# A change to a kernel

A Trainium2 kernel in raw Bass. Each change is traced through the code before it is run; then its result is given, and at the end why.

## The inputs

From the reference program:

~~~python
kernel_name = 'mk_sandwich_d1_jaxref_r4_e6cff5'
~~~

The reference program's inputs, by name, type and shape:

~~~text
L0_attn_x: float32 [8, 2048, 256]
L0_attn_Wk: float32 [256, 256]
L0_attn_Wq: float32 [256, 256]
L0_attn_Wv: float32 [256, 256]
L0_attn_Wo: float32 [256, 256]
L0_attn_bo: float32 [256]
L0_ffn_W_r: float32 [256, 256]
L0_ffn_W_k: float32 [256, 256]
L0_ffn_W_v: float32 [256, 256]
L0_ffn_mu_r: float32 [256]
L0_ffn_mu_k: float32 [256]
~~~

## The kernel

This version passes the check below. Parts that the changes do not touch are left out, as marked.

~~~python
from contextlib import ExitStack
import concourse.bass as bass
from concourse import mybir
F32 = mybir.dt.float32
F16 = mybir.dt.float16
ALU = mybir.AluOpType
ACT = mybir.ActivationFunctionType
AX = mybir.AxisListType
P = 128
HALF = P // 2
def sandwich(nc, x, Wk, Wq, Wv, Wo, bo, W_r, W_k, W_v, mu_r, mu_k, out):
    B, L, A = x.shape
    H, HS, M, ITERS = 16, 16, 64, 6
    KB = A // P
    HB = H // KB
    PAIRS, PB = H // 2, H // 2 // KB
    CH = 512
    NC, NT = L // CH, CH // P
    DEN = L // M
    TM = P // DEN
    EPS = 1e-5
    QSCALE = HS ** -0.5
    assert HS * HB == P and M == HALF and NC == 4 and NT == 4
    ctx = ExitStack()
    with ctx:
        def sb(name, shape, dt=F32, c=ctx):
            return c.enter_context(nc.sbuf_tensor(name, shape, dt))
        def sem(name):
            return ctx.enter_context(nc.semaphore(name))
        bank = [ctx.enter_context(nc.psum_tensor(f"bank{i}", [P, 512], F32)) for i in range(2)]
        wide = [ctx.enter_context(nc.psum_tensor(f"wide{i}", [P, 1024], F32)) for i in range(2)]
        acc = [ctx.enter_context(nc.psum_tensor(f"acc{i}", [P, 512], F32)) for i in range(2)]
        lm_dram = nc.dram_tensor("landmarks", [B, P, 4 * KB * M], F16).ap()
        zt_dram = nc.dram_tensor("inverse", [B, P, PAIRS * M], F32).ap()
# ... lines 35 to 51 left out
        wkT = sb("wkT", [P, KB, A])
# ... lines 53 to 60 left out
        NCONST = 17
        NW = 7 + 1 + 2
        part1 = ctx.enter_context(ExitStack())
        GR = 4
        ROWS = range(GR)
        NTL = NC * NT
# ... lines 67 to 80 left out
        X = [sb(f"X{s}", [P, PAIRS, M], c=part1) for s in ROWS]
        XT = [sb(f"XT{s}", [P, PAIRS, M], c=part1) for s in ROWS]
# ... lines 83 to 90 left out
        XS, ZS, SS = 64.0, 16.0, 16.0
# ... lines 92 to 116 left out
        STATS = ([("st", 0), ("st", 1)] + [k for s in range(2, GR) for k in (("pw", s - 2), ("st", s))]
# ... lines 118 to 126 left out
        def pm(t):
            return t.rearrange("p (a m) -> p a m", a=PAIRS)
        def of(steps, i, *key):
            return i * len(steps) + steps.index(key) + 1
# ... lines 131 to 133 left out
        xin = [sb(f"xin{i}", [P, NT, A], c=part2) for i in range(2)]
# ... lines 135 to 140 left out
        vv = sb("vv", [P, L // P, A], c=part2)
# ... lines 142 to 163 left out
        x2T = [sb(f"x2T{i}", [P, KB, CH + 1], c=part2) for i in range(2)]
        dx = sb("dx", [P, KB, CH], c=part2)
        xrT = sb("xrT", [P, KB, CH], c=part2)
        xkT = sb("xkT", [P, KB, CH], c=part2)
        sg = sb("sg", [P, NT, A], c=part2)
        ka = sb("ka", [P, KB, CH], c=part2)
        ob = [sb(f"ob{i}", [P, NT, A], c=part2) for i in range(2)]
        held = {e: sem(f"held_{n}") for e, n in ((nc.sync.engine, "sp"), (nc.vector.engine, "dve"), (nc.gpsimd.engine, "pool"), (nc.tensor.engine, "pe"))}
        def hold(eng):
            eng.sem_inc(held[eng.engine], 1)
        class Norm:
            def __init__(self, name, copies=1):
                self.st = sb(name + "_st", [P, NT, 6], c=part2)
                self.mv = [sb(f"{name}_mv{i}", [P, NT, 2], c=part2) for i in range(copies)]
                self.ln = sb(name + "_ln", [P, NT], c=part2)
                self.rstd = [sb(f"{name}_rstd{i}", [P, NT], c=part2) for i in range(copies)]
                self.stats_made = sem(name + "_stats")
                self.mv_made = sem(name + "_mv")
                self.ln_made = sem(name + "_ln")
                self.rstd_made = sem(name + "_rstd")
                self.applied = sem(name + "_applied")
                self.copies = copies
            def stats(self, dve, src, g, c):
                dve.wait_ge(self.mv_made, g)
                for t in range(NT):
                    ins = nc.vector.bn_stats(self.st[:, t, :], src[:, t, :])
                ins.then_inc(self.stats_made, 1)
                dve.wait_ge(self.stats_made, g + 1)
                if not (isinstance(g, int) and g < self.copies):
                    dve.wait_ge(self.applied, g + 1 - self.copies)
                hold(dve)
                for t in range(NT):
                    ins = nc.vector.bn_aggr(self.mv[c % self.copies][:, t, :], self.st[:, t, :])
                ins.then_inc(self.mv_made, 1)
            def root(self, act, g, c):
                act.wait_ge(self.rstd_made, g)
                act.wait_ge(self.mv_made, g + 1)
                nc.scalar.activation(self.ln[:, :], self.mv[c % self.copies][:, :, 1], ACT.Ln,
                                     bias=EPS).then_inc(self.ln_made, 1)
                act.wait_ge(self.ln_made, g + 1)
                nc.scalar.activation(self.rstd[c % self.copies][:, :], self.ln[:, :], ACT.Exp,
                                     scale=-0.5).then_inc(self.rstd_made, 1)
            def apply(self, dve, dst, src, g, c):
                dve.wait_ge(self.rstd_made, g + 1)
                k = c % self.copies
                for t in range(NT):
                    ins = nc.vector.tensor_scalar(dst[:, t, :], src[:, t, :], self.mv[k][:, t, 0:1],
                                                  self.rstd[k][:, t:t + 1], ALU.subtract, ALU.mult)
                ins.then_inc(self.applied, 1)
        norm_x = Norm("norm_x", 2)
# ... lines 214 to 217 left out
        x_in = [sem(f"x_in{i}") for i in range(2)]
        xhat_read = sem("xhat_read")
        bank_full = [sem(f"bank{i}_full") for i in range(2)]
        bank_drained = [sem(f"bank{i}_drained") for i in range(2)]
        wide_full = [sem(f"wide{i}_full") for i in range(2)]
        wide_drained = [sem(f"wide{i}_drained") for i in range(2)]
        acc_full = [sem(f"acc{i}_full") for i in range(2)]
        acc_drained = [sem(f"acc{i}_drained") for i in range(2)]
# ... lines 226 to 246 left out
        carry = sem("carry")
        dx_made = sem("dx_made")
        xr_made = sem("xr_made")
        xk_scaled = sem("xk_scaled")
        xk_made = sem("xk_made")
# ... lines 252 to 258 left out
        NEXT = ("X", "XA", "R", "A", "B1", "B2", "C1", "C2", "M", "F")
        PRO = [("X", 0), ("X", 1), ("XA", 0), ("R", 0), ("XA", 1), ("A", 0), ("X", 2), ("B1", 0), ("R", 1),
               ("B2", 0), ("XA", 2), ("C1", 0), ("A", 1), ("C2", 0), ("X", 3), ("B1", 1), ("R", 2), ("B2", 1),
               ("XA", 3), ("C1", 1), ("A", 2), ("C2", 1), ("B1", 2), ("R", 3), ("B2", 2), ("C1", 2), ("A", 3),
               ("C2", 2), ("B1", 3), ("B2", 3), ("C1", 3), ("C2", 3), ("M", 0),
               ("F", 0), ("F", 1), ("F", 2), ("F", 3)]
        BODY = [("W", 0), ("D", 0), ("E", 0), ("V", 0), ("X", 0), ("H", 0), ("D", 1), ("O", 0), ("XA", 0),
                ("E", 1), ("OA", 0), ("R", 0), ("X", 1), ("N", 0), ("XA", 1), ("A", 0), ("B1", 0), ("H", 1),
                ("NA", 0), ("B2", 0), ("T", 0), ("D", 2), ("O", 1), ("C1", 0), ("R", 1), ("OA", 1), ("X", 2),
                ("G1", 0), ("C2", 0), ("E", 2), ("N", 1), ("XA", 2), ("A", 1), ("B1", 1), ("H", 2), ("NA", 1),
                ("B2", 1), ("G2", 0), ("T", 1), ("D", 3), ("O", 2), ("C1", 1), ("GA", 0), ("R", 2), ("OA", 2),
                ("X", 3), ("G1", 1), ("C2", 1), ("E", 3), ("N", 2), ("XA", 3), ("A", 2), ("B1", 2), ("H", 3),
                ("NA", 2), ("B2", 2), ("G2", 1), ("T", 2), ("O", 3), ("C1", 2), ("GA", 1), ("R", 3), ("OA", 3),
                ("A", 3), ("C2", 2), ("B1", 3), ("G1", 2), ("B2", 3), ("N", 3), ("C1", 3), ("NA", 3),
                ("C2", 3), ("M", 0), ("F", 0), ("T", 3), ("G2", 2), ("F", 1), ("GA", 2), ("G1", 3), ("F", 2),
                ("G2", 3), ("GA", 3), ("F", 3)]
        LAST = [k for k in BODY if k[0] not in NEXT]
        USES = {"X": (0, 0, 0), "R": (1, 0, 0), "A": (2, 0, 1), "B1": (0, 1, 0), "B2": (0, 1, 0), "C1": (0, 1, 0), "C2": (0, 1, 0), "M": (1, 0, 0),
                "F": (0, 2, 0), "W": (1, 0, 1), "V": (1, 0, 0), "D": (1, 0, 0), "E": (0, 2, 0), "H": (1, 0, 1),
                "O": (1, 0, 0), "N": (0, 0, 0), "XA": (0, 0, 0), "OA": (0, 0, 0), "NA": (0, 0, 0), "GA": (0, 0, 0),
                "T": (1, 0, 0), "G1": (2, 0, 0), "G2": (1, 0, 0)}
        class Use:
            def __init__(self, counts):
                self.bank, self.wide, self.acc = counts
        def uses(stages, start):
            at, n = {}, list(start)
            for key in stages:
                at[key] = Use(n)
                n = [a + b for a, b in zip(n, USES[key[0]])]
            return at, n
        _, pro_n = uses(PRO, (0, 0, 0))
        _, body_n = uses(BODY, (0, 0, 0))
        def part2_program(eng, stage):
            at, _ = uses(PRO, (0, 0, 0))
            for key in PRO:
                if key[0] in stage:
                    stage[key[0]](at, 0, key[1])
            with eng.Fori(0, B - 1) as b:
                base = [p + b * n for p, n in zip(pro_n, body_n)]
                at, _ = uses(BODY, base)
                for key in BODY:
                    if key[0] in stage:
                        stage[key[0]](at, b + 1 if key[0] in NEXT else b, key[1])
            base = [p + (B - 1) * n for p, n in zip(pro_n, body_n)]
            at, _ = uses(LAST, base)
            for key in LAST:
                if key[0] in stage:
                    stage[key[0]](at, B - 1, key[1])
        def older(b, c):
            return b * NC + max(c - 1, 0)
        @block.sync
        def _(sp):
# ... lines 311 to 340 left out
            sp.wait_ge(setup2, 6)
            def load_bd(dst, lo, key, b, done):
                n = 2 if lo else 1
                src = lm_dram[bass.ds(b, 1)].rearrange("a p (t w k m) -> p (a t) w k m", t=2, w=2, k=KB)
                for h in range(HB):
                    r = slice(h * HS, (h + 1) * HS)
                    for t in range(n):
                        sp.dma_start(dst[r, t, :, h, :], src[r, t, key, :, :]).then_inc(done, 16)
            def stage_X(at, b, c):
                if c == 0:
                    if not isinstance(b, int):
                        sp.wait_ge(m3_max, b)
                        hold(sp)
                    load_bd(kA_bd, False, 1, b, kA_bd_in)
                    if isinstance(b, int):
                        load_bd(q_bd, True, 0, b, q_bd_in)
                if not (isinstance(b, int) and c < 2):
                    sp.wait_ge(norm_x.applied, b * NC + c - 1)
                    hold(sp)
                src = x[bass.ds(b, 1), c * CH:(c + 1) * CH, :].rearrange("a (t p) n -> p (a t) n", p=P)
                sp.dma_start(xin[c % 2][:, :, :], src).then_inc(x_in[c % 2], 16)
            def stage_F(at, b, c):
                if c:
                    return
                if not isinstance(b, int):
                    sp.wait_ge(k_bd_free, b)
                    sp.wait_ge(zt_free, b)
                    hold(sp)
                load_bd(kE_bd, True, 1, b, kE_bd_in)
                sp.dma_start(zt[:, :, :].rearrange("p a m -> p (a m)"),
                             zt_dram[bass.ds(b, 1)].rearrange("a p n -> p (a n)")).then_inc(zt_in, 16)
            def stage_W(at, b, c):
                if not isinstance(b, int):
                    sp.wait_ge(q_bd_free, b + 1)
                    hold(sp)
                    load_bd(q_bd, True, 0, b + 1, q_bd_in)
            def stage_E(at, b, c):
                sp.wait_ge(xm_made, older(b, c))
                hold(sp)
                src = x[bass.ds(b, 1), c * CH:(c + 1) * CH, :].rearrange("a (t p) n -> p (a t) n", p=P)
                sp.dma_start(xres[c % 2][:, :, :], src).then_inc(res_in[c % 2], 16)
            def stage_GA(at, b, c):
                sp.wait_ge(fin_made, b * NC + c + 1)
                hold(sp)
                dst = out[bass.ds(b, 1), c * CH:(c + 1) * CH, :].rearrange("a (t p) n -> p (a t) n", p=P)
                sp.dma_start(dst, ob[c % 2][:, :, :]).then_inc(fin_out[c % 2], 16)
            part2_program(sp, {"X": stage_X, "F": stage_F, "W": stage_W, "E": stage_E, "GA": stage_GA})
            for i in range(2):
                sp.wait_ge(fin_out[i], 16 * B * NC // 2)
        @block.gpsimd
        def _(pool):
            g = nc.gpsimd
            g.memset(ident[:, :], 0.0).then_inc(const_made, 1)
# ... lines 394 to 397 left out
            g.memset(neg_sel[:, :, :], 0.0).then_inc(const_made, 1)
            pool.wait_ge(const_made, 6)
            g.affine_select(out=ident[:, :], in_=ident[:, :], compare_op=ALU.not_equal, fill=1.0, base=0,
                            pattern=[[-1, P]], channel_multiplier=1).then_inc(const_made, 1)
            o = M - TM
            g.affine_select(out=pool_w[:, :], in_=pool_w[:, :], compare_op=ALU.is_ge, fill=0.0, base=DEN * o,
                            pattern=[[-DEN, 2 * M - TM]], channel_multiplier=1).then_inc(const_made, 1)
            pool.wait_ge(const_made, 8)
            g.affine_select(out=pool_w[:, :], in_=pool_w[:, :], compare_op=ALU.is_ge, fill=0.0,
                            base=DEN - 1 - DEN * o, pattern=[[DEN, 2 * M - TM]],
                            channel_multiplier=-1).then_inc(const_made, 1)
            g.affine_select(out=head_mask[:, :], in_=head_mask[:, :], compare_op=ALU.is_ge, fill=0.0, base=0,
                            pattern=[[-HS, HB]], channel_multiplier=1).then_inc(const_made, 1)
            pool.wait_ge(const_made, 10)
            g.affine_select(out=head_mask[:, :], in_=head_mask[:, :], compare_op=ALU.is_ge, fill=0.0,
                            base=HS - 1, pattern=[[HS, HB]], channel_multiplier=-1).then_inc(const_made, 1)
# ... lines 414 to 424 left out
            g.memset(ones4[0:PB, :], 1.0).then_inc(const_made, 1)
            pool.wait_ge(const_made, 7)
            g.tensor_tensor(eye[:, :], ident[:, 0:M], ident[:, M:P], ALU.add).then_inc(const_made, 1)
            for s in ROWS:
                for t in (XT_bd, ST_bd, ZT_bd):
                    g.memset(t[s][:, :, :, :], 0.0).then_inc(p_zero, 1)
            pool.wait_ge(p_pe, len(pe_steps) * B // GR)
            pool.wait_ge(p_dve, len(dve_steps) * B // GR)
            pool.wait_ge(lm_out, 16 * B)
            pool.wait_ge(zt_out, 16 * B)
            g.memset(q_bd[:, :, :, :, :], 0.0).then_inc(setup2, 1)
            g.memset(kA_bd[:, :, :, :, :], 0.0).then_inc(setup2, 1)
# ... lines 437 to 439 left out
            g.memset(m1T[:, :], 0.0).then_inc(setup2, 1)
            def stage_OA(at, b, c):
                n = b * NC + c
                pool.wait_ge(res_in[c % 2], 16 * (b * 2 + c // 2 + 1))
                pool.wait_ge(norm_y.applied, n + 1)
                pool.wait_ge(fin_made, b * NC + max(c - 2, 0))
                g.tensor_tensor(xm[c % 3][:, :, :], yy[:, :, :], xres[c % 2][:, :, :],
                                ALU.add).then_inc(xm_made, 1)
            def stage_GA(at, b, c):
                pool.wait_ge(norm_f.applied, b * NC + c + 1)
                g.tensor_tensor(ob[c % 2][:, :, :], ob[c % 2][:, :, :], xm[c % 3][:, :, :],
                                ALU.add).then_inc(fin_made, 1)
            part2_program(pool, {"OA": stage_OA, "GA": stage_GA})
        @block.scalar
        def _(act):
            sc = nc.scalar
            nc.scalar.preload_act_table_set("natural_log_exp_and_others")
            for w, dst in enumerate([wrT, wkT, wvT]):
                act.wait_ge(wT_full, w + 1)
                sc.activation(dst[:, :, :], wide[w % 2][:, 0:KB * A].rearrange("p (k n) -> p k n", k=KB),
                              ACT.Copy).then_inc(wT_drained, 1)
            act.wait_ge(p_zero, 3 * GR)
            with act.Fori(0, B // GR) as i:
# ... lines 463 to 467 left out
                for s in ROWS:
                    act.wait_ge(p_pe, of(pe_steps, i, "lT", s))
                    sc.activation(xlT[s][:, :, :], pb[s][1][:, 0:KB * M].rearrange("p (k m) -> p k m", k=KB),
                                  ACT.Copy).then_inc(p_act, 1)
                for s in ROWS:
                    act.wait_ge(p_pe, of(pe_steps, i, "qk", s))
                    qk = pb[s][0][:, 0:2 * KB * M].rearrange("p (a k m) -> p a k m", a=2, k=KB)
                    sc.activation(qlT[s][:, 0, :, :], qk[:, 0, :, :], ACT.Copy, scale=QSCALE).then_inc(p_act, 1)
                    sc.activation(qlT[s][:, 1, :, :], qk[:, 1, :, :], ACT.Copy).then_inc(p_act, 1)
                    act.wait_ge(p_act, of(act_steps, i, "kl", s))
# ... lines 478 to 491 left out
                def high(name, it, s, dst, src, scale):
                    act.wait_ge(p_pe, of(pe_steps, i, name, it, s))
                    sc.activation(dst[s][:, :, 0, :], pm(src), ACT.Copy, scale=scale).then_inc(p_act, 1)
# ... lines 495 to 518 left out
            act.wait_ge(zt_out, 16 * B)
            def stage_X(at, b, c):
                if not (isinstance(b, int) and c < 2):
                    act.wait_ge(norm_x.applied, b * NC + c - 1)
                norm_x.root(act, b * NC + c, c)
            def stage_R(at, b, c):
                u, a = at["R", c].bank, at["R", c].acc
                for k in range(KB):
                    act.wait_ge(bank_full[k], u + 1)
                    sc.activation(xT[:, k, :], bank[k][:, :], ACT.Copy).then_inc(bank_drained[k], 1)
            def stage_A(at, b, c):
                u, a = at["A", c].bank, at["A", c].acc
                span = slice(c * CH, (c + 1) * CH)
                for k in range(KB):
                    act.wait_ge(bank_full[k], u + 1)
                    sc.activation(qh[:, k, span], bank[k][:, :], ACT.Copy, scale=QSCALE).then_inc(q_hi, 1)
                for k in range(KB):
                    act.wait_ge(acc_full[k], a + 1)
                    sc.activation(kh[:, k, span], acc[k][:, :], ACT.Copy).then_inc(k_hi, 1)
            def stage_F(at, b, c):
                u = at["F", 0].wide
                for t in range(c * NT, (c + 1) * NT):
                    act.wait_ge(wide_full[t % 2], u + t // 2 + 1)
                    if t >= 2:
                        act.wait_ge(e3_read, b * (NC * NT - 1) + t - 1)
                    sc.activation(e3[t % 2][:, :], wide[t % 2][:, :], ACT.Exp).then_inc(wide_drained[t % 2], 1)
            def stage_W(at, b, c):
                a = at["W", 0].acc
                act.wait_ge(acc_full[0], a + 1)
                sc.activation(uT[:, :], acc[0][:, 0:KB * P], ACT.Copy).then_inc(acc_drained[0], 1)
                act.wait_ge(acc_full[1], a + 1)
                sc.activation(rs3[:, :], acc[1][:, 0:256], ACT.Copy).then_inc(acc_drained[1], 1)
            def stage_V(at, b, c):
                u = at["V", 0].bank
                for j in range(2):
                    r = slice(j * HALF, (j + 1) * HALF)
                    act.wait_ge(bank_full[j], u + 1)
                    act.wait_ge(setup2, 6)
                    sc.activation(wbd[r, :, j, :], bank[j][r, 0:PAIRS * HS].rearrange("p (a d) -> p a d", a=PAIRS),
                                  ACT.Copy).then_inc(bank_drained[j], 1)
            def stage_D(at, b, c):
                u = at["D", c]
                for j in range(2):
                    act.wait_ge(bank_full[j], u.bank + 1)
                    sc.activation(m1T[0:H, j * 256:(j + 1) * 256], bank[j][0:H, 0:256],
                                  ACT.Copy).then_inc(bank_drained[j], 1)
            def stage_E(at, b, c):
                u = at["E", c]
                for j in range(PAIRS // 2):
                    act.wait_ge(wide_full[j % 2], u.wide + j // 2 + 1)
                    sc.activation(p1[:, 2 * j:2 * j + 2, :], wide[j % 2][:, :].rearrange("p (a n) -> p a n", a=2),
                                  ACT.Exp).then_inc(wide_drained[j % 2], 1)
            def stage_H(at, b, c):
                u, n = at["H", c].bank, b * NC + c
                for k in range(KB):
                    act.wait_ge(bank_full[k], u + 1)
                    act.wait_ge(acc_drained[k], at["H", c].acc)
                    sc.activation(rc[:, k, :], bank[k][:, :], ACT.Ln).then_inc(bank_drained[k], 1)
                    act.wait_ge(bank_drained[k], u + 1)
                    sc.activation(rc[:, k, :], rc[:, k, :], ACT.Exp, scale=-1.0).then_inc(rc_made, 1)
            def stage_O(at, b, c):
                u, n = at["O", c].bank, b * NC + c
                norm_y.root(act, n, c)
            def stage_N(at, b, c):
                norm_m.root(act, b * NC + c, c)
            def stage_T(at, b, c):
                u, n = at["T", c].bank, b * NC + c
                act.wait_ge(carry, n)
                act.wait_ge(xk_made, older(b, c))
                for k in range(KB):
                    act.wait_ge(bank_full[k], u + 1)
                    sc.activation(x2T[c % 2][:, k, 1:CH + 1], bank[k][:, :], ACT.Copy).then_inc(bank_drained[k], 1)
            def stage_G1(at, b, c):
                u, n = at["G1", c].bank, b * NC + c
                act.wait_ge(norm_f.stats_made, n)
                for j in range(2):
                    act.wait_ge(bank_full[j], u + 1)
                    sc.activation(sg[:, 2 * j:2 * j + 2, :], bank[j][:, :].rearrange("p (t n) -> p t n", t=2),
                                  ACT.Exp, scale=-1.0).then_inc(bank_drained[j], 1)
                for k in range(KB):
                    act.wait_ge(bank_full[k], u + 2)
                    sc.activation(ka[:, k, :], bank[k][:, :], ACT.Relu).then_inc(bank_drained[k], 1)
                for k in range(KB):
                    act.wait_ge(bank_drained[k], u + 2)
                ins = sc.activation(ka[:, :, :], ka[:, :, :], ACT.Square)
                ins.then_inc(ka_made, 1)
                for j in range(2):
                    act.wait_ge(bank_drained[j], u + 1)
                sc.activation(sg[:, :, :], sg[:, :, :], ACT.Ln, bias=1.0).then_inc(sg_ln, 1)
                act.wait_ge(sg_ln, n + 1)
                sc.activation(sg[:, :, :], sg[:, :, :], ACT.Exp, scale=-1.0).then_inc(sg_made, 1)
            def stage_G2(at, b, c):
                n = b * NC + c
                act.wait_ge(norm_f.applied, n)
                norm_f.root(act, n, c)
            part2_program(act, {"X": stage_X, "R": stage_R, "A": stage_A, "V": stage_V, "D": stage_D, "F": stage_F, "W": stage_W, "E": stage_E, "H": stage_H, "O": stage_O, "N": stage_N, "T": stage_T, "G1": stage_G1,
                                "G2": stage_G2})
        @block.vector
        def _(dve):
# ... lines 618 to 629 left out
                def done(*k):
                    dve.wait_ge(p_dve, of(dve_steps, i, *k))
# ... lines 632 to 683 left out
                def low(hi_key, dst, src, scale):
                    dve.wait_ge(p_act, of(act_steps, i, *hi_key))
                    v.scalar_tensor_tensor(out=dst[:, :, 1, :], in0=src, scalar=scale, in1=dst[:, :, 0, :],
                                           op0=ALU.mult, op1=ALU.subtract).then_inc(p_dve, 1)
                def blocks(lo_key, dst, src):
                    done(*lo_key)
                    for j in range(2):
                        r = slice(j * HALF, (j + 1) * HALF)
                        ins = v.tensor_copy(dst[r, :, :, j * M:(j + 1) * M], src[r, :, :, :])
                    ins.then_inc(p_dve, 1)
# ... lines 694 to 739 left out
            dve.wait_ge(zt_out, 16 * B)
            def stage_X(at, b, c):
                dve.wait_ge(x_in[c % 2], 16 * (b * 2 + c // 2 + 1))
                norm_x.stats(dve, xin[c % 2], b * NC + c, c)
            def stage_XA(at, b, c):
                if not (isinstance(b, int) and c < 2):
                    dve.wait_ge(xhat_read, b * NC + c - 1)
                norm_x.apply(dve, xhat[c % 2], xin[c % 2], b * NC + c, c)
            def stage_A(at, b, c):
                u, n = at["A", c], b * NC + c
                span = slice(c * CH, (c + 1) * CH)
                for k in range(KB):
                    dve.wait_ge(q_hi, n * KB + k + 1)
                    v.scalar_tensor_tensor(out=ql[:, k, span], in0=bank[k][:, :], scalar=QSCALE, in1=qh[:, k, span],
                                           op0=ALU.mult, op1=ALU.subtract).then_inc(bank_drained[k], 1)
                for k in range(KB):
                    dve.wait_ge(k_hi, n * KB + k + 1)
                    v.tensor_tensor(kl[:, k, span], acc[k][:, :], kh[:, k, span],
                                    ALU.subtract).then_inc(acc_drained[k], 1)
                for j in range(2):
                    dve.wait_ge(bank_full[j], u.bank + 2)
                    v.tensor_copy(vv[:, c * NT + 2 * j:c * NT + 2 * j + 2, :],
                                  bank[j][:, :].rearrange("p (t n) -> p t n", t=2)).then_inc(bank_drained[j], 1)
            def row_maxima(at, b, c, half):
                u = at[f"B{half + 1}", c]
                for j in (2 * half, 2 * half + 1):
                    dve.wait_ge(wide_full[j % 2], u.wide + 1)
                    v.tensor_reduce(m3[:, 2 * j:2 * j + 2, c], wide[j % 2][:, :].rearrange("p (a n) -> p a n", a=2),
                                    AX.X, ALU.max).then_inc(wide_drained[j % 2], 1)
            def token_maxima(at, b, c, half):
                u = at[f"C{half + 1}", c]
                for t in (2 * half, 2 * half + 1):
                    dve.wait_ge(wide_full[t % 2], u.wide + 1)
                    v.tensor_reduce(m1[:, c * NT + t, :], wide[t % 2][:, :].rearrange("p (h m) -> p h m", h=H),
                                    AX.X, ALU.max).then_inc(wide_drained[t % 2], 1)
            def stage_M(at, b, c):
                u = at["M", 0]
                dve.wait_ge(wide_drained[1], u.wide)
                v.tensor_reduce(m3m[:, :], m3[:, :, :], AX.X, ALU.max).then_inc(m3_max, 1)
                for k in range(KB):
                    dve.wait_ge(bank_full[k], u.bank + 1)
                    v.scalar_tensor_tensor(out=nmax[0:PB, k, :, :],
                                           in0=bank[k][0:PB, 0:P].unsqueeze(1).to_broadcast([PB, PB, P]), scalar=-1.0,
                                           in1=ident[0:PB, 0:PB].unsqueeze(2).to_broadcast([PB, PB, P]),
                                           op0=ALU.mult, op1=ALU.mult).then_inc(bank_drained[k], 1)
            def stage_W(at, b, c):
                u = at["W", 0].bank
                dve.wait_ge(bank_full[1], u + 1)
                v.reciprocal(rr3[:, :], bank[1][:, 0:PAIRS]).then_inc(bank_drained[1], 1)
                dve.wait_ge(bank_full[0], u + 1)
                dve.wait_ge(bank_drained[1], u + 1)
                for j in range(2):
                    r = slice(j * HALF, (j + 1) * HALF)
                    ins = v.tensor_tensor(un[r, :, :],
                                          bank[0][r, 0:KB * P].rearrange("p (a h d) -> p a h d", h=2, d=HS)[:, :, j, :],
                                          rr3[r, :].unsqueeze(2).to_broadcast([HALF, PAIRS, HS]), ALU.mult)
                ins.then_inc(bank_drained[0], 1)
            def stage_H(at, b, c):
                a, n = at["H", c].acc, b * NC + c
                for k in range(KB):
                    dve.wait_ge(acc_full[k], a + 1)
                    dve.wait_ge(rc_made, n * KB + k + 1)
                    v.tensor_tensor(oT[:, k, :], acc[k][:, :], rc[:, k, :], ALU.mult).then_inc(acc_drained[k], 1)
            def stage_O(at, b, c):
                u, n = at["O", c].bank, b * NC + c
                dve.wait_ge(xm_made, n)
                for j in range(2):
                    dve.wait_ge(bank_full[j], u + 1)
                    v.tensor_tensor(yy[:, 2 * j:2 * j + 2, :], bank[j][:, :].rearrange("p (t n) -> p t n", t=2),
                                    bo_all[:, :].unsqueeze(1).to_broadcast([P, 2, A]),
                                    ALU.add).then_inc(bank_drained[j], 1)
                for j in range(2):
                    dve.wait_ge(bank_drained[j], u + 1)
                norm_y.stats(dve, yy, n, c)
            def stage_OA(at, b, c):
                norm_y.apply(dve, yy, yy, b * NC + c, c)
            def stage_N(at, b, c):
                n = b * NC + c
                dve.wait_ge(xm_made, n + 1)
                norm_m.stats(dve, xm[c % 3], n, c)
            def stage_NA(at, b, c):
                dve.wait_ge(x2h_read, b * NC + c)
                norm_m.apply(dve, x2h, xm[c % 3], b * NC + c, c)
            def stage_T(at, b, c):
                u, n = at["T", c].bank, b * NC + c
                dve.wait_ge(xk_made, n)
                if c == 0:
                    v.memset(x2T[0][:, :, 0:1], 0.0).then_inc(carry, 1)
                else:
                    v.tensor_copy(x2T[c % 2][:, :, 0:1], x2T[(c + 1) % 2][:, :, CH:CH + 1]).then_inc(carry, 1)
                dve.wait_ge(carry, n + 1)
                for k in range(KB):
                    dve.wait_ge(bank_drained[k], u + 1)
                cur, prev = x2T[c % 2][:, :, 1:CH + 1], x2T[c % 2][:, :, 0:CH]
                v.tensor_tensor(dx[:, :, :], cur, prev, ALU.subtract).then_inc(dx_made, 1)
                dve.wait_ge(dx_made, n + 1)
                for w, dst, made in ((0, xrT, xr_made), (1, xkT, xk_made)):
                    for k in range(KB):
                        ins = v.scalar_tensor_tensor(out=dst[:, k, :], in0=dx[:, k, :], scalar=mu[:, w, k:k + 1],
                                                     in1=x2T[c % 2][:, k, 0:CH], op0=ALU.mult, op1=ALU.add)
                    ins.then_inc(made, 1)
            def stage_G2(at, b, c):
                u, n = at["G2", c].bank, b * NC + c
                dve.wait_ge(sg_made, n + 1)
                dve.wait_ge(fin_out[c % 2], 16 * (b * 2 + c // 2))
                for j in range(2):
                    dve.wait_ge(bank_full[j], u + 1)
                    v.tensor_tensor(ob[c % 2][:, 2 * j:2 * j + 2, :], bank[j][:, :].rearrange("p (t n) -> p t n", t=2),
                                    sg[:, 2 * j:2 * j + 2, :], ALU.mult).then_inc(bank_drained[j], 1)
                for j in range(2):
                    dve.wait_ge(bank_drained[j], u + 1)
                norm_f.stats(dve, ob[c % 2], n, c)
            def stage_GA(at, b, c):
                norm_f.apply(dve, ob[c % 2], ob[c % 2], b * NC + c, c)
            part2_program(dve, {"X": stage_X, "XA": stage_XA, "OA": stage_OA, "NA": stage_NA, "GA": stage_GA, "A": stage_A, "B1": lambda at, b, c: row_maxima(at, b, c, 0),
# ... lines 855 to 859 left out
        def _(pe):
# ... lines 861 to 873 left out
            def heads(dst, left, right, sem_value=None):
                for a in range(PAIRS):
                    for j in range(2):
                        r = slice(j * HALF, (j + 1) * HALF)
                        ins = mm(dst[r, a * M:(a + 1) * M], left[r, a, :], right(r, a), start=True, stop=True)
                return ins
            pe.wait_ge(eyes_made, 4)
            def product(dst, left, right, added=()):
                for a in range(PAIRS):
                    terms = [(l(a), r) for l, r in added]
                    terms += [(left[:, a, 0, :], right[:, a, 0, :]), (left[:, a, 0, :], right[:, a, 1, :]),
                              (left[:, a, 1, :], right[:, a, 0, :])]
                    for n, (l, r) in enumerate(terms):
                        ins = mm(dst[:, a * M:(a + 1) * M], l, r, start=(n == 0), stop=(n == len(terms) - 1))
                return ins
# ... lines 889 to 953 left out
            def stage_R(at, b, c):
                u, n = at["R", c], b * NC + c
                pe.wait_ge(norm_x.applied, n + 1)
                for k in range(KB):
                    pe.wait_ge(bank_drained[k], u.bank)
                    for t in range(NT):
                        ins = tr(bank[k][:, t * P:(t + 1) * P], xhat[c % 2][:, t, k * P:(k + 1) * P], ident[:, :])
                    ins.then_inc(bank_full[k], 1)
# ... lines 962 to 983 left out
            def row_maxima(at, b, c, half):
                u, a0 = at[f"B{half + 1}", c], at["A", c]
                span = slice(c * CH, (c + 1) * CH)
                for k in range(KB):
                    pe.wait_ge(acc_drained[k], a0.acc + 1)
                if c == 0:
                    pe.wait_ge(q_bd_in, 16 * 2 * HB * (b + 1))
                for j in (2 * half, 2 * half + 1):
                    pe.wait_ge(wide_drained[j % 2], u.wide)
                    for a in range(2):
                        k, q = (2 * j + a) // PB, (2 * j + a) % PB
                        ins = mm(wide[j % 2][:, a * CH:(a + 1) * CH],
                                 q_bd[:, 0, k, 2 * q:2 * q + 2, :].rearrange("p h m -> p (h m)"), kh[:, k, span],
                                 start=True, stop=True)
                    ins.then_inc(wide_full[j % 2], 1)
# ... lines 999 to 1011 left out
            def stage_M(at, b, c):
                u = at["M", 0]
                for j in range(2):
                    pe.wait_ge(bank_drained[j], u.bank)
                    pe.wait_ge(wide_drained[j], u.wide)
                    pe.wait_ge(acc_drained[j], u.acc)
                pe.wait_ge(m3_max, b + 1)
                for k in range(KB):
                    tr(bank[k][0:PB, 0:P], m3m[:, k * PB:(k + 1) * PB], ident[:, :]).then_inc(bank_full[k], 1)
            def stage_F(at, b, c):
                u = at["F", 0]
                NTL = NC * NT
                def sums(t):
                    pe.wait_ge(wide_drained[t % 2], u.wide + t // 2 + 1)
                    if t == 0:
                        for j in range(2):
                            pe.wait_ge(acc_drained[j], at["F", 0].acc)
                    first, last = t == 0, t == NTL - 1
                    for q in range(4):
                        ins = mm(acc[1][32 * q:32 * q + 32, 0:256], ones32[:, :], e3[t % 2][:, q * 256:(q + 1) * 256],
                                 start=first, stop=last, skip_group_check=True)
                    if last:
                        ins.then_inc(acc_full[1], 1)
                    for a in range(PAIRS):
                        k, q = a // PB, a % PB
                        ins = mm(acc[0][32 * q:32 * q + 32, k * P:(k + 1) * P], vv[:, t, 32 * a:32 * a + 32],
                                 e3[t % 2][:, a * P:(a + 1) * P], start=(first and k == 0), stop=last,
                                 skip_group_check=True)
                    ins.then_inc(acc_full[0] if last else e3_read, 1)
                if c == 0:
                    for k in range(KB):
                        pe.wait_ge(bank_drained[k], at["M", 0].bank + 1)
                for t in range(c * NT, (c + 1) * NT):
                    pe.wait_ge(wide_drained[t % 2], u.wide + t // 2)
                    tok = slice(t * P, (t + 1) * P)
                    for k in range(KB):
                        dst = wide[t % 2][:, k * 512:(k + 1) * 512]
                        qb = [q_bd[:, e, k, :, :].rearrange("p h m -> p (h m)") for e in range(2)]
                        mm(dst, ones4[:, :], nmax[:, k, :, :].rearrange("p a n -> p (a n)"), start=True, stop=False)
                        mm(dst, kh[:, k, tok], qb[0], start=False, stop=False)
                        mm(dst, kh[:, k, tok], qb[1], start=False, stop=False)
                        ins = mm(dst, kl[:, k, tok], qb[0], start=False, stop=True)
                    ins.then_inc(wide_full[t % 2], 1)
                    if t:
                        sums(t - 1)
                if c == NC - 1:
                    sums(NTL - 1)
            def stage_W(at, b, c):
                u, a0 = at["W", 0].bank, at["W", 0].acc
                pe.wait_ge(acc_drained[0], a0 + 1)
                pe.wait_ge(bank_drained[0], u)
                for k in range(KB):
                    ins = tr(bank[0][:, k * P:(k + 1) * P], uT[:, k * P:(k + 1) * P], ident[:, :])
                    if k == 0:
                        ins.then_inc(q_bd_free, 1)
                ins.then_inc(bank_full[0], 1)
                pe.wait_ge(acc_drained[1], a0 + 1)
                pe.wait_ge(bank_drained[1], u)
                for h in range(2):
                    ins = mm(bank[1][:, 0:PAIRS].rearrange("p (q h) -> p h q", h=2)[:, h, :],
                             rs3[:, h * P:(h + 1) * P], ident[:, 0:P:32], start=True, stop=True)
                ins.then_inc(bank_full[1], 1)
            def stage_V(at, b, c):
                u, w = at["V", 0].bank, at["W", 0].bank + 1
                pe.wait_ge(zt_in, 16 * (b + 1))
                pe.wait_ge(bank_drained[0], w)
                for j in range(2):
                    pe.wait_ge(bank_drained[j], u)
                hold(pe)
                for j in range(2):
                    r = slice(j * HALF, (j + 1) * HALF)
                    for a in range(PAIRS):
                        ins = mm(bank[j][r, a * HS:(a + 1) * HS], zt[r, a, :], un[r, a, :], start=True, stop=True)
                    ins.then_inc(bank_full[j], 1)
            def stage_D(at, b, c):
                u = at["D", c]
                for j in range(2):
                    pe.wait_ge(bank_drained[j], u.bank)
                    for t in range(2):
                        ins = tr(bank[j][0:H, t * P:(t + 1) * P], m1[:, c * NT + 2 * j + t, :], ident[:, :])
                    ins.then_inc(bank_full[j], 1)
# ... lines 1093 to 1134 left out
            def stage_O(at, b, c):
                u, h = at["O", c].bank, at["H", c].acc
                for k in range(KB):
                    pe.wait_ge(acc_drained[k], h + 1)
                for j in range(2):
                    pe.wait_ge(bank_drained[j], u)
                    for t in range(2):
                        dst = bank[j][:, t * A:(t + 1) * A]
                        tok = slice((2 * j + t) * P, (2 * j + t + 1) * P)
                        for k in range(KB):
                            ins = mm(dst, oT[:, k, tok], wo[:, k, :], start=(k == 0), stop=(k == KB - 1))
                    ins.then_inc(bank_full[j], 1)
            def stage_T(at, b, c):
                u, n = at["T", c].bank, b * NC + c
                pe.wait_ge(norm_m.applied, n + 1)
                for k in range(KB):
                    pe.wait_ge(bank_drained[k], u)
                    for t in range(NT):
                        ins = tr(bank[k][:, t * P:(t + 1) * P], x2h[:, t, k * P:(k + 1) * P], ident[:, :])
                    ins.then_inc(bank_full[k], 1)
            def stage_G1(at, b, c):
                u, n = at["G1", c].bank, b * NC + c
                pe.wait_ge(xr_made, n + 1)
                for j in range(2):
                    pe.wait_ge(bank_drained[j], u)
                    for t in range(2):
                        tok = slice((2 * j + t) * P, (2 * j + t + 1) * P)
                        for k in range(KB):
                            ins = mm(bank[j][:, t * A:(t + 1) * A], xrT[:, k, tok], wrT[:, k, :], start=(k == 0),
                                     stop=(k == KB - 1))
                            if j == 0 and t == 0 and k == 0:
                                ins.then_inc(x2h_read, 1)
                    ins.then_inc(bank_full[j], 1)
                pe.wait_ge(xk_made, n + 1)
                for o in range(KB):
                    pe.wait_ge(bank_drained[o], u + 1)
                    for k in range(KB):
                        ins = mm(bank[o][:, :], wkT[:, k, o * P:(o + 1) * P], xkT[:, k, :], start=(k == 0),
                                 stop=(k == KB - 1))
                    ins.then_inc(bank_full[o], 1)
            def stage_G2(at, b, c):
                u, n = at["G2", c].bank, b * NC + c
                pe.wait_ge(ka_made, n + 1)
                for j in range(2):
                    pe.wait_ge(bank_drained[j], u)
                    for t in range(2):
                        tok = slice((2 * j + t) * P, (2 * j + t + 1) * P)
                        for k in range(KB):
                            ins = mm(bank[j][:, t * A:(t + 1) * A], ka[:, k, tok], wvT[:, k, :], start=(k == 0),
                                     stop=(k == KB - 1))
                    ins.then_inc(bank_full[j], 1)
            part2_program(pe, {"R": stage_R, "A": stage_A, "B1": lambda at, b, c: row_maxima(at, b, c, 0),
                                "B2": lambda at, b, c: row_maxima(at, b, c, 1),
# ... lines 1188 to 1191 left out
_INS = ["L0_attn_x", "L0_attn_Wk", "L0_attn_Wq", "L0_attn_Wv", "L0_attn_Wo", "L0_attn_bo", "L0_ffn_W_r",
        "L0_ffn_W_k", "L0_ffn_W_v", "L0_ffn_mu_r", "L0_ffn_mu_k"]
def kernel(**inputs):
# ... lines 1195 to 1199 left out
    for name in _INS:
        a = np.ascontiguousarray(inputs[name])
        arrays[f"in_{name}"] = a
        args.append(nc.dram_tensor(f"in_{name}", a.shape, mybir.dt.from_np(a.dtype), kind="ExternalInput").ap())
    shape = inputs["L0_attn_x"].shape
    args.append(nc.dram_tensor("out", shape, F32, kind="ExternalOutput").ap())
# ... lines 1206 to 1208 left out
~~~

## The check

Each version is built for the chip and then run in the instruction-level simulator with its race detector on. The run must end, and the outputs must be finite and agree with the reference within bounds. A version can fail by a data race, a semaphore race, a deadlock, NaN or inf, wrong values, a read of memory that it has not written, or a refusal by the build. The simulator fills memory that was never written with NaN and refuses most reads of bytes that still belong to an earlier tile.

## Change 1, to the kernel above

~~~diff
--- before.py
+++ after.py
@@ -263,12 +263,12 @@
                ("C2", 2), ("B1", 3), ("B2", 3), ("C1", 3), ("C2", 3), ("M", 0),
                ("F", 0), ("F", 1), ("F", 2), ("F", 3)]
         BODY = [("W", 0), ("D", 0), ("E", 0), ("V", 0), ("X", 0), ("H", 0), ("D", 1), ("O", 0), ("XA", 0),
-                ("E", 1), ("OA", 0), ("R", 0), ("X", 1), ("N", 0), ("XA", 1), ("A", 0), ("B1", 0), ("H", 1),
-                ("NA", 0), ("B2", 0), ("T", 0), ("D", 2), ("O", 1), ("C1", 0), ("R", 1), ("OA", 1), ("X", 2),
-                ("G1", 0), ("C2", 0), ("E", 2), ("N", 1), ("XA", 2), ("A", 1), ("B1", 1), ("H", 2), ("NA", 1),
-                ("B2", 1), ("G2", 0), ("T", 1), ("D", 3), ("O", 2), ("C1", 1), ("GA", 0), ("R", 2), ("OA", 2),
-                ("X", 3), ("G1", 1), ("C2", 1), ("E", 3), ("N", 2), ("XA", 3), ("A", 2), ("B1", 2), ("H", 3),
-                ("NA", 2), ("B2", 2), ("G2", 1), ("T", 2), ("O", 3), ("C1", 2), ("GA", 1), ("R", 3), ("OA", 3),
+                ("E", 1), ("OA", 0), ("R", 0), ("N", 0), ("X", 1), ("A", 0), ("XA", 1), ("B1", 0), ("H", 1),
+                ("NA", 0), ("B2", 0), ("T", 0), ("D", 2), ("O", 1), ("C1", 0), ("R", 1), ("OA", 1), ("G1", 0),
+                ("C2", 0), ("X", 2), ("E", 2), ("N", 1), ("XA", 2), ("A", 1), ("B1", 1), ("H", 2), ("NA", 1),
+                ("B2", 1), ("G2", 0), ("T", 1), ("D", 3), ("O", 2), ("C1", 1), ("R", 2), ("OA", 2), ("GA", 0),
+                ("G1", 1), ("C2", 1), ("X", 3), ("E", 3), ("N", 2), ("XA", 3), ("A", 2), ("B1", 2), ("H", 3),
+                ("NA", 2), ("B2", 2), ("G2", 1), ("T", 2), ("O", 3), ("C1", 2), ("R", 3), ("OA", 3), ("GA", 1),
                 ("A", 3), ("C2", 2), ("B1", 3), ("G1", 2), ("B2", 3), ("N", 3), ("C1", 3), ("NA", 3),
                 ("C2", 3), ("M", 0), ("F", 0), ("T", 3), ("G2", 2), ("F", 1), ("GA", 2), ("G1", 3), ("F", 2),
                 ("G2", 3), ("GA", 3), ("F", 3)]
@@ -276,7 +276,13 @@
         USES = {"X": (0, 0, 0), "R": (1, 0, 0), "A": (2, 0, 1), "B1": (0, 1, 0), "B2": (0, 1, 0), "C1": (0, 1, 0), "C2": (0, 1, 0), "M": (1, 0, 0),
                 "F": (0, 2, 0), "W": (1, 0, 1), "V": (1, 0, 0), "D": (1, 0, 0), "E": (0, 2, 0), "H": (1, 0, 1),
                 "O": (1, 0, 0), "N": (0, 0, 0), "XA": (0, 0, 0), "OA": (0, 0, 0), "NA": (0, 0, 0), "GA": (0, 0, 0),
-                "T": (1, 0, 0), "G1": (2, 0, 0), "G2": (1, 0, 0)}
+                "T": (1, 0, 0), "G1": (1, 0, 1), "G2": (1, 0, 0),
+                ("G1", NC - 1): (2, 0, 0)}
+        def gate_key_banks(at, c):
+            u = at["G1", c]
+            if c < NC - 1:
+                return acc, acc_full, acc_drained, u.acc
+            return bank, bank_full, bank_drained, u.bank + 1
         class Use:
             def __init__(self, counts):
                 self.bank, self.wide, self.acc = counts
@@ -284,7 +290,7 @@
             at, n = {}, list(start)
             for key in stages:
                 at[key] = Use(n)
-                n = [a + b for a, b in zip(n, USES[key[0]])]
+                n = [a + b for a, b in zip(n, USES.get(key, USES.get(key[0])))]
             return at, n
         _, pro_n = uses(PRO, (0, 0, 0))
         _, body_n = uses(BODY, (0, 0, 0))
@@ -346,6 +352,12 @@
                     r = slice(h * HS, (h + 1) * HS)
                     for t in range(n):
                         sp.dma_start(dst[r, t, :, h, :], src[r, t, key, :, :]).then_inc(done, 16)
+            def load_x(b, c):
+                if not (isinstance(b, int) and c < 2):
+                    sp.wait_ge(norm_x.applied, b * NC + c - 1)
+                    hold(sp)
+                src = x[bass.ds(b, 1), c * CH:(c + 1) * CH, :].rearrange("a (t p) n -> p (a t) n", p=P)
+                sp.dma_start(xin[c % 2][:, :, :], src).then_inc(x_in[c % 2], 16)
             def stage_X(at, b, c):
                 if c == 0:
                     if not isinstance(b, int):
@@ -354,11 +366,11 @@
                     load_bd(kA_bd, False, 1, b, kA_bd_in)
                     if isinstance(b, int):
                         load_bd(q_bd, True, 0, b, q_bd_in)
-                if not (isinstance(b, int) and c < 2):
-                    sp.wait_ge(norm_x.applied, b * NC + c - 1)
-                    hold(sp)
-                src = x[bass.ds(b, 1), c * CH:(c + 1) * CH, :].rearrange("a (t p) n -> p (a t) n", p=P)
-                sp.dma_start(xin[c % 2][:, :, :], src).then_inc(x_in[c % 2], 16)
+                if isinstance(b, int):
+                    load_x(b, c)
+            def stage_XA(at, b, c):
+                if not isinstance(b, int) and c < 2:
+                    load_x(b, c + 2)
             def stage_F(at, b, c):
                 if c:
                     return
@@ -371,6 +383,8 @@
                              zt_dram[bass.ds(b, 1)].rearrange("a p n -> p (a n)")).then_inc(zt_in, 16)
             def stage_W(at, b, c):
                 if not isinstance(b, int):
+                    load_x(b + 1, 0)
+                    load_x(b + 1, 1)
                     sp.wait_ge(q_bd_free, b + 1)
                     hold(sp)
                     load_bd(q_bd, True, 0, b + 1, q_bd_in)
@@ -384,7 +398,7 @@
                 hold(sp)
                 dst = out[bass.ds(b, 1), c * CH:(c + 1) * CH, :].rearrange("a (t p) n -> p (a t) n", p=P)
                 sp.dma_start(dst, ob[c % 2][:, :, :]).then_inc(fin_out[c % 2], 16)
-            part2_program(sp, {"X": stage_X, "F": stage_F, "W": stage_W, "E": stage_E, "GA": stage_GA})
+            part2_program(sp, {"X": stage_X, "XA": stage_XA, "F": stage_F, "W": stage_W, "E": stage_E, "GA": stage_GA})
             for i in range(2):
                 sp.wait_ge(fin_out[i], 16 * B * NC // 2)
         @block.gpsimd
@@ -445,11 +459,19 @@
                 pool.wait_ge(fin_made, b * NC + max(c - 2, 0))
                 g.tensor_tensor(xm[c % 3][:, :, :], yy[:, :, :], xres[c % 2][:, :, :],
                                 ALU.add).then_inc(xm_made, 1)
+            def stage_T(at, b, c):
+                u, n = at["T", c].bank, b * NC + c
+                pool.wait_ge(xk_made, n)
+                pool.wait_ge(carry, n + 1)
+                for k in range(KB):
+                    pool.wait_ge(bank_drained[k], u + 1)
+                g.tensor_tensor(dx[:, :, :], x2T[c % 2][:, :, 1:CH + 1], x2T[c % 2][:, :, 0:CH],
+                                ALU.subtract).then_inc(dx_made, 1)
             def stage_GA(at, b, c):
                 pool.wait_ge(norm_f.applied, b * NC + c + 1)
                 g.tensor_tensor(ob[c % 2][:, :, :], ob[c % 2][:, :, :], xm[c % 3][:, :, :],
                                 ALU.add).then_inc(fin_made, 1)
-            part2_program(pool, {"OA": stage_OA, "GA": stage_GA})
+            part2_program(pool, {"OA": stage_OA, "T": stage_T, "GA": stage_GA})
         @block.scalar
         def _(act):
             sc = nc.scalar
@@ -535,6 +557,11 @@
                 for k in range(KB):
                     act.wait_ge(acc_full[k], a + 1)
                     sc.activation(kh[:, k, span], acc[k][:, :], ACT.Copy).then_inc(k_hi, 1)
+                for j in range(2):
+                    act.wait_ge(bank_full[j], u + 2)
+                    sc.activation(vv[:, c * NT + 2 * j:c * NT + 2 * j + 2, :],
+                                  bank[j][:, :].rearrange("p (t n) -> p t n", t=2), ACT.Copy)\
+                        .then_inc(bank_drained[j], 1)
             def stage_F(at, b, c):
                 u = at["F", 0].wide
                 for t in range(c * NT, (c + 1) * NT):
@@ -595,11 +622,12 @@
                     act.wait_ge(bank_full[j], u + 1)
                     sc.activation(sg[:, 2 * j:2 * j + 2, :], bank[j][:, :].rearrange("p (t n) -> p t n", t=2),
                                   ACT.Exp, scale=-1.0).then_inc(bank_drained[j], 1)
-                for k in range(KB):
-                    act.wait_ge(bank_full[k], u + 2)
-                    sc.activation(ka[:, k, :], bank[k][:, :], ACT.Relu).then_inc(bank_drained[k], 1)
-                for k in range(KB):
-                    act.wait_ge(bank_drained[k], u + 2)
+                src, full, drained, a = gate_key_banks(at, c)
+                for k in range(KB):
+                    act.wait_ge(full[k], a + 1)
+                    sc.activation(ka[:, k, :], src[k][:, :], ACT.Relu).then_inc(drained[k], 1)
+                for k in range(KB):
+                    act.wait_ge(drained[k], a + 1)
                 ins = sc.activation(ka[:, :, :], ka[:, :, :], ACT.Square)
                 ins.then_inc(ka_made, 1)
                 for j in range(2):
@@ -756,10 +784,6 @@
                     dve.wait_ge(k_hi, n * KB + k + 1)
                     v.tensor_tensor(kl[:, k, span], acc[k][:, :], kh[:, k, span],
                                     ALU.subtract).then_inc(acc_drained[k], 1)
-                for j in range(2):
-                    dve.wait_ge(bank_full[j], u.bank + 2)
-                    v.tensor_copy(vv[:, c * NT + 2 * j:c * NT + 2 * j + 2, :],
-                                  bank[j][:, :].rearrange("p (t n) -> p t n", t=2)).then_inc(bank_drained[j], 1)
             def row_maxima(at, b, c, half):
                 u = at[f"B{half + 1}", c]
                 for j in (2 * half, 2 * half + 1):
@@ -827,11 +851,6 @@
                     v.memset(x2T[0][:, :, 0:1], 0.0).then_inc(carry, 1)
                 else:
                     v.tensor_copy(x2T[c % 2][:, :, 0:1], x2T[(c + 1) % 2][:, :, CH:CH + 1]).then_inc(carry, 1)
-                dve.wait_ge(carry, n + 1)
-                for k in range(KB):
-                    dve.wait_ge(bank_drained[k], u + 1)
-                cur, prev = x2T[c % 2][:, :, 1:CH + 1], x2T[c % 2][:, :, 0:CH]
-                v.tensor_tensor(dx[:, :, :], cur, prev, ALU.subtract).then_inc(dx_made, 1)
                 dve.wait_ge(dx_made, n + 1)
                 for w, dst, made in ((0, xrT, xr_made), (1, xkT, xk_made)):
                     for k in range(KB):
@@ -1166,12 +1185,13 @@
                                 ins.then_inc(x2h_read, 1)
                     ins.then_inc(bank_full[j], 1)
                 pe.wait_ge(xk_made, n + 1)
+                dst, full, drained, a = gate_key_banks(at, c)
                 for o in range(KB):
-                    pe.wait_ge(bank_drained[o], u + 1)
+                    pe.wait_ge(drained[o], a)
                     for k in range(KB):
-                        ins = mm(bank[o][:, :], wkT[:, k, o * P:(o + 1) * P], xkT[:, k, :], start=(k == 0),
+                        ins = mm(dst[o][:, :], wkT[:, k, o * P:(o + 1) * P], xkT[:, k, :], start=(k == 0),
                                  stop=(k == KB - 1))
-                    ins.then_inc(bank_full[o], 1)
+                    ins.then_inc(full[o], 1)
             def stage_G2(at, b, c):
                 u, n = at["G2", c].bank, b * NC + c
                 pe.wait_ge(ka_made, n + 1)
~~~

### Trace

1. The hunks, in order.
 - BODY is reordered. X, N, A, XA, GA and G1 move among their neighbours.
 - USES gives G1 (1,0,1) and ("G1", 3) (2,0,0). `gate_key_banks` picks acc or bank.
 - `uses` looks up the full key first.
 - SP gets `load_x`, called from X in the prologue, from XA (c < 2) and from W. It touches xin, x_in and norm_x.applied.
 - Pool gets `stage_T`, which writes dx and reads x2T.
 - ACT stage_A gets the vv copies, and DVE loses them.
 - ACT and PE stage_G1 use the chosen banks.
 - DVE stage_T loses the dx subtract and its carry and bank_drained waits.

2. Does every x chunk load exactly once?
 - In PRO, b is the int 0, so X loads chunks 0 to 3 and XA loads none.
 - In loop trip b, W calls `load_x(b + 1, 0)` and `load_x(b + 1, 1)`. XA 0 and XA 1 carry b+1 and load chunks 2 and 3.
 - LAST holds no X or XA, and W with the int B-1 skips. The final loop trip is B-2 and loads batch B-1.
 - That is two DMAs per slot per batch, matching `16 * (b * 2 + c // 2 + 1)`.

3. Is a slot of xin overwritten early?
 - In trip 0, `load_x(1,0)` waits applied >= 3, so chunk 2 of batch 0 is consumed. `load_x(1,1)` waits >= 4, which covers chunk 3.
 - `load_x(1,2)` waits >= 5, which is XA 0 of batch 1. `load_x(1,3)` waits >= 6, which is XA 1.
 - These waits also keep two DMAs of one x_in semaphore from being in flight together, the hazard the Trainium skill's DMA page warns of. The slot is safe.

4. Can SP block something it must itself feed?
 - Its loop order is W, E0, X0, XA0, E1, XA1, E2, GA0, E3, GA1, GA2, GA3.
 - XA1's wait needs DVE to reach XA 1 through O0, XA0, OA0, N0, X1 and A0. N0 needs xm_made from pool OA 0, and E0 has already loaded its xres.
 - GA0 needs fin_made 4b+1. Pool GA 0 follows OA 2, whose xres comes from E2, issued earlier. E3 follows and feeds only OA 3.
 - No cycle is found here.

5. Norms with one copy, under the new order.
 - DVE G2 1 needs norm_f.applied of GA 0. The list has OA2, GA0, G1 1, ..., G2 1.
 - G2 2 follows GA 1, and G2 3 follows GA 2.
 - norm_x has two copies, and X 2 now follows XA 1.
 - ACT takes N 0 then X 1, as DVE does, and ACT's A 0 follows both.

6. xm slots are c % 3. OA 3 rewrites slot 0 and waits fin_made >= 4b+1, which is GA 0, ahead of it in the pool queue. GA 1 after OA 3 reads slot 1, which is untouched.

7. Pool stage_T: who writes its inputs?
 - Columns 1..512 come from ACT. The line `pool.wait_ge(bank_drained[k], u + 1)` covers both k.
 - Column 0 comes from DVE, and `carry` >= n+1 covers it.
 - The WAR on dx is closed by `pool.wait_ge(xk_made, n)`. That increment sits on the last instruction of the xk group, after the xr group on the same strict FIFO queue.
 - The operands are fp32 in SBUF, so the ban on GpSimd in PSUM is not met.

8. DVE lost its own bank_drained wait. Does it still see ACT's x2T columns?
 - It waits `dx_made` >= n+1, and pool's increment comes after pool's waits on bank_drained and carry. The order is transitive, and it also covers DVE's own column 0 write.
 - In the next chunk, the carry copy reads column CH of the other buffer, which the previous dx_made wait already covers.
 - ACT rewrites x2T[c%2] for chunk c+2 after xk_made >= 4b+c+1, so chunk c's xk is finished, and with it pool's read. For chunk 0 the bound is 4b, all of the previous batch.

9. Pool queue cycles. The order is OA0, T0, OA1, T1, OA2, GA0, T2, OA3, GA1, T3, GA2, GA3. Each T waits on the DVE carry and ACT's copy of the same T. DVE places O1 and OA1 after T0, and GA0 before T2. Nothing is inverted.

10. vv on ACT.
 - It waits bank_full >= u+2. PE's second fill needs the first drain, by DVE after q_hi, which ACT gives before waiting. No cycle results.
 - PE reads vv in F after `bank_drained[k]` reaches M's bank+1, and PE's M waited for all earlier drains.
 - Overwriting the previous batch's vv: ACT already waited in W for acc_full, raised by the last F matmuls, and TensorE completes matmuls in order.
 - DVE waits that leaned on bank_full u+2: token_maxima waits wide_full, and ql and kl are gated by q_hi and k_hi. None is lost.

11. acc counts.
 - Acc users in the body are W, H0, A0, H1, G1 0, A1, H2, G1 1, A2, H3, A3, G1 2. Then F fills what the next W counts.
 - G1 3 falls between F 0 and F 2, while acc holds F's running sums. `("G1", NC - 1): (2, 0, 0)` keeps it on bank, with base u.bank+1 as before.
 - F's acc value equals the next W's value, because nothing later in the list counts acc.
 - G1 0 on PE waits acc_drained >= u.acc, which is H 1's drain by DVE. The M and F waits on acc_drained include G1 2, which ACT drains before its F 0.

12. ACT G1 on acc.
 - `act.wait_ge(full[k], a + 1)`, Relu, `drained`, then the wait a+1 before Square. After that bank_drained u+1 covers sg.
 - G2's old read of ka is over, since norm_f.stats_made >= n means PE's G2 was read out.
 - Each matmul starts at k == 0 over a full 512-column bank, so stale has_written bits are cleared. F's later start flags clear again.

13. ACT H waits acc_drained >= at H.acc before rewriting rc. G1 sits between two H stages, and its fill waited on the earlier DVE drain, so the meaning holds. In ACT's queue G1 0 precedes H 2, so no self-wait arises.

14. Does the next acc user after G1 wait for ACT's drain? A 1 follows G1 0 and A 2 follows G1 1. PE stage_A and stage_H are left out, so their waits cannot be read. The printed M, F and W lines wait on counted drains, and A carries an acc count. This remains unproved.

15. x2h: NA 1 needs x2h_read from G1 0, which precedes it. G1 1 precedes NA 2, and G1 2 precedes NA 3.

16. Weighing. No printed line yields a race, cycle or miscount. The riskiest new access is the gate's key product in acc, beside F's sums and A's keys. The G1 3 entry closes the first, and `pe.wait_ge(drained[o], a)` closes the entry side. The exit side rests on unseen PE waits, where a race would be the form of failure. The forecast is a pass.

Verdict before the run: it passes the check (chance of passing: 84 in 100).

### Result

The version passed the check.

## Why change 1 passed

A near version failed with a data race:

~~~text
PsumBankConflict: PSUM bank conflict (core 0): PE WRITE(acc0) and the earlier Activation READ(acc0) both use PSUM bank 6, partitions 0-31, and nothing orders them: the earlier instruction is Activation instruction #597 and engine PE is only synchronized with Activation instructions through #594.
Prior Instruction I-2060 : ACT Activation wait:S[acc0_full]>=R[Activation_tmp_2057] out=[dt.float32@ka_set:[[1024, 128], [1, 512]]] in=[dt.float32@acc0_set:[[512, 128], [1, 512]], 0, 1, 0] func=ActivationFunctionType.Relu  update:S[acc0_drained]++1
[cut]
~~~

From that version to this one:

~~~diff
--- before.py
+++ after.py
@@ -277,5 +277,11 @@
                 "F": (0, 2, 0), "W": (1, 0, 1), "V": (1, 0, 0), "D": (1, 0, 0), "E": (0, 2, 0), "H": (1, 0, 1),
                 "O": (1, 0, 0), "N": (0, 0, 0), "XA": (0, 0, 0), "OA": (0, 0, 0), "NA": (0, 0, 0), "GA": (0, 0, 0),
-                "T": (1, 0, 0), "G1": (1, 0, 1), "G2": (1, 0, 0)}
+                "T": (1, 0, 0), "G1": (1, 0, 1), "G2": (1, 0, 0),
+                ("G1", NC - 1): (2, 0, 0)}
+        def gate_key_banks(at, c):
+            u = at["G1", c]
+            if c < NC - 1:
+                return acc, acc_full, acc_drained, u.acc
+            return bank, bank_full, bank_drained, u.bank + 1
         class Use:
             def __init__(self, counts):
@@ -285,5 +291,5 @@
             for key in stages:
                 at[key] = Use(n)
-                n = [a + b for a, b in zip(n, USES[key[0]])]
+                n = [a + b for a, b in zip(n, USES.get(key, USES.get(key[0])))]
             return at, n
         _, pro_n = uses(PRO, (0, 0, 0))
@@ -617,10 +623,10 @@
                     sc.activation(sg[:, 2 * j:2 * j + 2, :], bank[j][:, :].rearrange("p (t n) -> p t n", t=2),
                                   ACT.Exp, scale=-1.0).then_inc(bank_drained[j], 1)
-                a = at["G1", c].acc
-                for k in range(KB):
-                    act.wait_ge(acc_full[k], a + 1)
-                    sc.activation(ka[:, k, :], acc[k][:, :], ACT.Relu).then_inc(acc_drained[k], 1)
-                for k in range(KB):
-                    act.wait_ge(acc_drained[k], a + 1)
+                src, full, drained, a = gate_key_banks(at, c)
+                for k in range(KB):
+                    act.wait_ge(full[k], a + 1)
+                    sc.activation(ka[:, k, :], src[k][:, :], ACT.Relu).then_inc(drained[k], 1)
+                for k in range(KB):
+                    act.wait_ge(drained[k], a + 1)
                 ins = sc.activation(ka[:, :, :], ka[:, :, :], ACT.Square)
                 ins.then_inc(ka_made, 1)
@@ -1180,10 +1186,11 @@
                     ins.then_inc(bank_full[j], 1)
                 pe.wait_ge(xk_made, n + 1)
+                dst, full, drained, a = gate_key_banks(at, c)
                 for o in range(KB):
-                    pe.wait_ge(acc_drained[o], at["G1", c].acc)
+                    pe.wait_ge(drained[o], a)
                     for k in range(KB):
-                        ins = mm(acc[o][:, :], wkT[:, k, o * P:(o + 1) * P], xkT[:, k, :], start=(k == 0),
+                        ins = mm(dst[o][:, :], wkT[:, k, o * P:(o + 1) * P], xkT[:, k, :], start=(k == 0),
                                  stop=(k == KB - 1))
-                    ins.then_inc(acc_full[o], 1)
+                    ins.then_inc(full[o], 1)
             def stage_G2(at, b, c):
                 u, n = at["G2", c].bank, b * NC + c
~~~

The easiest place to break is G1 3. BODY puts it after `("F", 1)` and before `("F", 2)`, while acc[0] and acc[1] hold F's running sums. F waits for acc drains only under `if t == 0:`, so no acc wait later in F would notice a reader of acc. The line that keeps it right is `("G1", NC - 1): (2, 0, 0)`, with `if c < NC - 1:` in `gate_key_banks` and the full-key lookup in `uses`. G1 3 then fills, drains and counts `bank`; G1 0 to 2 use acc before F begins.

The near version sent every G1 to acc. Its message names an unordered PE write after the ACT Relu read of acc0 that writes ka. Partitions 0-31 fit the `acc[0][32 * q:32 * q + 32, ...]` matmul at q = 0, so the writer is likely `sums(7)` in F 2. That call needs the exp of t = 7, which ACT issues in F 1, before its G1 3. This fits PE being synchronized only through #594, short of #597.

From the code, G1 3's start matmuls would also have overwritten the partial sums; the run stopped at the conflict, so wrong values were not run. The rule that two engines need an order on one PSUM bank and quadrant comes from the message and the Trainium skill's PSUM page.

On a chip. No chip run of this version is shown, and a pass in the simulator leaves that open.

The trace in hindsight. The forecast was right. Step 11 decided it: G1 3 is kept on bank while acc holds F's sums. It did not say that F waits for acc drains only at t = 0, which is why the near version raced.

Step 4 is false in "GA1, GA2, GA3": SP's F 0, with its k_bd_free and zt_free waits and its loads, stands between GA1 and GA2, and the trace never tested it. The pass shows no deadlock there.

Steps 10 and 14 rested on PE's stage_A, which is left out, step 14 also on its left-out stage_H. Step 5's single copy for the other norms rests on left-out lines. The pass settles step 14's open doubt for the simulated run: no conflict arose at the next acc user after G1.

To carry over. When a stage is moved onto PSUM banks that another stage accumulates in across several list entries, check each instance's place in the list against that open accumulation. Check too whether the accumulating stage waits for drains after its first matmul.
